# A change to a kernel

A Trainium2 kernel in raw Bass for eight cores. Each change is traced through the code before it is run; then its result is given, and at the end why.

## The inputs

From the reference program:

~~~python
kernel_name = 'mk_seq_postln_d1_jaxref_1024_c6b7c8'
~~~

The reference program's inputs, by name, type and shape, before any split over the cores:

~~~text
L0_attn_x: float32 [8, 2048, 1024]
L0_attn_Wq: float32 [1024, 1024]
L0_attn_bq: float32 [1024]
L0_attn_Wk: float32 [1024, 1024]
L0_attn_bk: float32 [1024]
L0_attn_Wv: float32 [1024, 1024]
L0_attn_bv: float32 [1024]
L0_attn_Wo: float32 [1024, 1024]
L0_attn_bo: float32 [1024]
L0_attn_Wrf: float32 [1, 16, 64, 64]
L0_ffn_base_W: float32 [1024, 1024]
L0_ffn_base_b: float32 [1024]
L0_ffn_disc_mu: float32 [8, 1024]
L0_ffn_disc_sigma: float32 [8, 1024]
L0_ffn_down_W: float32 [8, 1024, 64]
L0_ffn_down_b: float32 [8, 64]
L0_ffn_up_W: float32 [8, 64, 1024]
L0_ffn_up_b: float32 [8, 1024]
L0_ffn_conv_W: float32 [8, 1024, 1024]
L0_ffn_conv_b: float32 [8, 1024]
~~~

## The kernel

This version passes the check below. Parts that the changes do not touch are left out, as marked.

~~~python
from contextlib import ExitStack
import numpy as np
import concourse.bass as bass
import concourse.mybir as mybir
from concourse.bass_utils import run_bass_kernel_spmd
F32 = mybir.dt.float32
BF16 = mybir.dt.bfloat16
AF = mybir.ActivationFunctionType
ALU = mybir.AluOpType
AX = mybir.AxisListType
NCORES = 8
L = 2048
D = 1024
C = 8
LT = 16
E = 8
EPS_ATTN = 1e-6
EPS_LN = 1e-5
W3_H = 0
W3_MSEL = 2048
W3_WD = 3072
W3_WU = 3584
W3_CB = 4104
W3_BB = 3072
Y_MSTAT = 3072
Y_MCOLS = 3312
Y_LTERM = 3328
Y_DISC = 3456
Y_MTMP = 3648
S_EX = 1
S_T = 2
S_DEN = 3
S_LN = 4
S_WO = 7
S_ADD = 8
S_RS = 9
S_AP = 10
S_X2T = 11
NSTEP = S_X2T + 31
NST = 6
HELD = (6, 7, 8)
LAST = [6, 7, 8, 0, 9, 1, 10, 2, 11, 3, 12, 13, 4, 14, 15, 5]
PART = (3, 7, 11, 14, 15)
BSTEP = [33, 34, 35, 36, 37, 38, 39, 40]
def build_program():
    nc = bass.Bass("TRN2", target_bir_lowering=False)
    def din(name, shape, dt=F32):
        return nc.dram_tensor(name, shape, dt, kind="ExternalInput").ap()
# ... lines 49 to 69 left out
    out = nc.dram_tensor("out", [L, D], F32, kind="ExternalOutput").ap()
    out_t = out.rearrange("(t p) d -> t p d", p=128)
    with ExitStack() as ctx:
        def sb(name, shape, dt=BF16):
            return ctx.enter_context(nc.sbuf_tensor(name, shape, dt))
        def pst(name):
            return ctx.enter_context(nc.psum_tensor(name, [128, 512], F32))
        xt = sb("xt", [128, 16384])
        xr = sb("xr", [128, 16384])
        ekr = sb("ekr", [128, 16384])
        w1 = sb("w1", [128, 8192])
        w2 = sb("w2", [128, 8192])
        w3 = sb("w3", [128, 8192])
        w4 = sb("w4", [128, 8192])
        yt = sb("yt", [128, 8192])
        gt = sb("gt", [128, 8192])
        kring = sb("kring", [128, 3072])
        nring = sb("nring", [128, 1024])
# ... lines 88 to 95 left out
        dcol = sb("dcol", [128, 24], F32)
        dbf = sb("dbf", [128, 16])
        dprow = sb("dprow", [1, 128])
# ... lines 99 to 118 left out
        bias = ekr.bitcast(F32)[:, 4352:5376]
        bqw = gt[:, 4096:6144].rearrange("p (k c m) -> p k c m", k=2, c=C)
        pb = [pst(f"pb{i}") for i in range(8)]
        pbb = [p.bitcast(BF16) for p in pb]
        def sem(name):
            return ctx.enter_context(nc.semaphore(name))
# ... lines 125 to 144 left out
        y_mm = sem("y_mm")
# ... lines 146 to 148 left out
        n_mm = sem("n_mm")
        g_mm = sem("g_mm")
# ... lines 151 to 164 left out
        y_ev = sem("y_ev")
        g_eva = sem("g_eva")
# ... lines 167 to 177 left out
        v_eps = sem("v_eps")
        v_nz = sem("v_nz")
        k2_sq = sem("k2_sq")
        acc_r = sem("acc_r")
# ... lines 182 to 184 left out
        dblk_ev = sem("dblk_ev")
        nt_ev = sem("nt_ev")
        g_evv = sem("g_evv")
        v_disc = sem("v_disc")
        b_col = sem("b_col")
        a_ev = sem("a_ev")
        b_ev = sem("b_ev")
        mx_rd = sem("mx_rd")
        sub_ad = sem("sub_ad")
# ... lines 194 to 210 left out
        nmb = sem("nmb")
        phn = sem("phn")
        g_hone = sem("g_hone")
        def kt(i):
            return kring[:, (i % 3) * 512:(i % 3) * 512 + 512]
        def k2(i):
            return kring[:, 1536 + (i % 3) * 512:2048 + (i % 3) * 512]
        def lnd(i):
            return kring.bitcast(F32)[:, (i % 2) * 512:(i % 2) * 512 + 512]
        def rd(i):
            return kring[:, 2048 + (i % 2) * 512:2560 + (i % 2) * 512]
        def phi(i):
            return ekr[:, (i % 8) * 512:(i % 8) * 512 + 512]
        def eqr(i):
            return ekr[:, 4096 + (i % 3) * 512:4608 + (i % 3) * 512]
        def subr(i):
            return ekr.bitcast(F32)[:, 2816 + (i % 3) * 512:3328 + (i % 3) * 512]
        def mxn(i):
            return mx[:, (i % 3) * 8:(i % 3) * 8 + 8]
        def dblk(c):
            return nring[:, c * 128:c * 128 + 128]
        def w0(c):
            return w0pb[:, c * 128:c * 128 + 128]
        def x2t(lt, kc):
            b = (lt // 4) * 4096 + kc * 512 + (lt % 4) * 128
            return xt[:, b:b + 128]
        G_EVA = [2, 3, 5, 6, 8, 9, 11, 12]
        G_EVV = [0, 1, 1, 2, 2, 3, 3, 4]
        def x2t_wait(e, lt):
            e.wait_ge(d_x2[lt % 2], 16 * (lt // 2 + 1))
            if lt >= 1:
                e.wait_ge(d_x2[(lt - 1) % 2], 16 * ((lt - 1) // 2 + 1))
        def ek4(i):
            ltb, c = divmod(i, 8)
            e = ekr[:, ltb * 4096:ltb * 4096 + 4096].rearrange("p (j f) -> p j f", j=4)
            return e[:, :, c * 128:c * 128 + 128]
        def lns(lt):
            return lnst[:, (lt % 4) * 20:(lt % 4) * 20 + 20]
        blk = ctx.enter_context(nc.Block())
        @blk.tensor
        def _(t):
            for i in range(33):
                if i < 32:
# ... lines 254 to 260 left out
                    for kc in range(C):
                        if i == 0 and kc % 2 == 0:
                            t.wait_ge(d_x0[kc // 2], 16)
                        mm = t.matmul(pb[i % 2][:, 0:512],
                                      w1[:, c * 1024 + kc * 128:c * 1024 + kc * 128 + 128],
                                      xt[:, ltb * 4096 + kc * 512:ltb * 4096 + kc * 512 + 512],
                                      start=(kc == 0), stop=(kc == C - 1))
                    mm.then_inc(k_mm, 1)
                if i >= 1:
                    n = i - 1
# ... lines 271 to 275 left out
                    for j in range(4):
                        o = pb[2 + n % 2][:, j * 128:j * 128 + 128]
                        t.matmul(o, kt(n)[:, j * 128:j * 128 + 128], w0(n % 8), start=True,
                                 stop=False)
                        mm = t.matmul(o, k2(n)[:, j * 128:j * 128 + 128], negmask_s[:],
                                      start=False, stop=True)
                    mm.then_inc(ek_mm, 1)
            t.wait_ge(ek_ex, 32)
            for g in range(16):
                half, kc = divmod(g, 8)
                if g >= 4:
                    t.wait_ge(y_ev, g - 3)
                for lt in range(LT):
                    if g == 0 and lt % 4 == 0:
                        t.wait_ge(d_xr[lt // 4], 16)
                    mm = t.matmul(pb[g % 4][:, 0:512],
                                  xr[:, lt * 1024 + kc * 128:lt * 1024 + kc * 128 + 128],
                                  ekr[:, lt * 1024 + half * 512:lt * 1024 + half * 512 + 512],
                                  start=(lt == 0), stop=(lt == LT - 1))
                mm.then_inc(y_mm, 1)
                if g == 1:
                    t.wait_ge(acc_a, 24)
                    t.wait_ge(d_const, 80)
                    for c in range(C):
                        mm = t.matmul(pb[4][:, c:c + 1], acc[:, c * 128:c * 128 + 128],
                                      onesf_s[:, 0:1], start=True, stop=True)
                    mm.then_inc(dcol_mm, 1)
                if g == 3:
                    t.wait_ge(d_ch, 1)
                    t.matmul(pb[5][:, 0:8], blk1_s[:], dcol[:, 0:8], start=True,
                             stop=True).then_inc(z_mm, 1)
                if g == 5:
                    t.wait_ge(d_ch, 5)
                    t.wait_ge(d_ident, 16)
                    for c in range(C):
                        t.matmul(pb[6 + c // 4][0:1, (c % 4) * 128:(c % 4) * 128 + 128],
                                 dbf[:, c:c + 1], identb_s[:], start=True, stop=True)
                    t.matmul(pb[4][0:1, 128:256], dbf[:, 8:9], identb_s[:], start=True,
                             stop=True).then_inc(drow_mm, 1)
                if g >= 8:
                    for i in (2 * g - 16, 2 * g - 15):
# ... lines 317 to 320 left out
                        if i >= 2:
                            t.wait_ge(a_ev, i - 1)
                        for j in range(4):
                            wb = (qh * 4 + j) * 1024 + qk * 128
                            mm = t.matmul(pb[6 + i % 2][:, j * 128:j * 128 + 128],
                                          w2[:, wb:wb + 128], w0(qh * 4 + j), start=True,
                                          stop=True)
                        mm.then_inc(a_mm, 1)
            t.wait_ge(b_col, 2)
            for c in range(C):
                o = pb[4 + c // 4][:, (c % 4) * 128:(c % 4) * 128 + 128]
                t.matmul(o, bqw[:, 0, c, :], w0(c), start=True, stop=False)
                mm = t.matmul(o, bqw[:, 1, c, :], w0(c), start=False, stop=True)
            mm.then_inc(b_mm, 1)
            t.wait_ge(d_wv, 16)
            t.wait_ge(d_wo, 16)
            t.wait_ge(d_rows, 16)
            t.wait_ge(drow_ev, 1)
            t.wait_ge(y_ev, 16)
            for s in range(C + 2):
                if s < C:
                    nb = pb[(0, 1, 6)[s % 3]]
                    if s == 2:
                        t.wait_ge(a_ev, 15)
                    if s >= 3:
                        t.wait_ge(nt_ev, s - 2)
                    for kc in range(C):
                        b = kc * 1024 + s * 128
                        t.matmul(nb[:, 0:128], w3[:, b:b + 128], yt[:, b:b + 128],
                                 start=(kc == 0), stop=False)
                    t.matmul(nb[:, 0:128], kring[0:1, s * 128:s * 128 + 128],
                             kring[0:1, 2048 + s * 128:2176 + s * 128],
                             start=False, stop=True).then_inc(n_mm, 1)
                if s >= 2:
                    c = s - 2
                    t.wait_ge(nt_ev, c + 1)
                    if c == 1:
                        t.wait_ge(b_ev, 1)
                    if c >= 2:
                        t.wait_ge(g_eva, G_EVA[c - 2])
                        if c % 2 == 1:
                            t.wait_ge(g_evv, G_EVV[c - 2])
                    for half in range(2):
                        o = pb[2 + 2 * (c % 2) + half][:, 0:512]
                        mm = t.matmul(o, nring[:, c * 128:c * 128 + 128],
                                      w4[:, c * 1024 + half * 512:c * 1024 + half * 512 + 512],
                                      start=True, stop=(c > 0))
                        if c == 0:
                            mm = t.matmul(o, dprow[:],
                                          kring[0:1, 1024 + half * 512:1536 + half * 512],
                                          start=False, stop=True)
                        mm.then_inc(g_mm, 1)
            def base(lt, oh, bank, alone):
                for kc in range(C):
                    wb = kc * 1024 + oh * 512
                    mm = t.matmul(bank[:, 0:512], x2t(lt, kc), w2[:, wb:wb + 512],
                                  start=(kc == 0), stop=(alone and kc == C - 1))
                return mm
            def base_aside(lt, oh, bank):
                x2t_wait(t, lt)
                base(lt, oh, bank, True).then_inc(base_mm, 1)
            for g in range(NSTEP):
                n = g
                if n < 32:
                    lt, half = divmod(n, 2)
                    if n == 0:
                        t.wait_ge(a_ev, 16)
                        t.wait_ge(nt_ev, 8)
                    if n >= 2:
                        t.wait_ge(s_ad, n - 1)
                    for kc in range(C):
                        wb = kc * 1024 + half * 512
                        mm = t.matmul(pb[n % 2][:, 0:512], x2t(lt, kc), w1[:, wb:wb + 512],
                                      start=(kc == 0), stop=(kc == C - 1))
                    mm.then_inc(s_mm, 1)
                n = g - S_WO
                if 0 <= n < 32:
                    lt, half = divmod(n, 2)
                    t.wait_ge(phn, 2 * lt + 2)
                    if n == 0:
                        t.wait_ge(g_eva, 12)
                        t.wait_ge(g_evv, 4)
                    if n >= 2:
                        t.wait_ge(res_ad, n - 1)
                    for c in range(C):
                        mm = t.matmul(pb[5 + half][:, 0:512],
                                      phi(2 * lt + c // 4)[:, (c % 4) * 128:(c % 4) * 128 + 128],
                                      gt[:, c * 1024 + half * 512:c * 1024 + half * 512 + 512],
                                      start=(c == 0), stop=(c == C - 1))
                    mm.then_inc(wo_mm, 1)
                if g in BSTEP:
                    i = BSTEP.index(g)
                    if i == 0:
                        t.wait_ge(d_wbase, 16)
                        t.wait_ge(s_ad, 32)
                    if i >= 2:
                        t.wait_ge(st_ad, i - 1)
                    base_aside(i // 2, i % 2, pb[i % 2])
                n = g - S_DEN
                if 0 <= n < 32:
                    if n == 0:
                        t.wait_ge(dblk_ev, 1)
                    t.wait_ge(d_t[n % 3], 16 * (n // 3 + 1))
                    if n >= 1:
                        t.wait_ge(den_ln, n)
                    for j in range(4):
                        mm = t.matmul(pb[4][:, j * 128:j * 128 + 128], dblk((n % 2) * 4 + j),
                                      phi(n)[:, j * 128:j * 128 + 128], start=True, stop=True)
                    mm.then_inc(den_mm, 1)
                if g == NSTEP - 1:
                    base_aside(4, 0, pb[2])
            def held(i, oh):
                base(HELD[i], oh, pb[2 * i + oh], False)
            base_aside(4, 1, pb[3])
            t.wait_ge(den_ln, 32)
            base_aside(5, 0, pb[4])
            t.wait_ge(res_ad, 32)
            base_aside(5, 1, pb[5])
            t.wait_ge(st_ad, 8)
            held(0, 0)
            t.wait_ge(l_ch, 4)
            t.matmul(pb[6][:, 0:8], onesf_s[:], lsum[:, 0:8], start=True,
                     stop=True).then_inc(loss_mm, 1)
            held(0, 1)
            t.wait_ge(st_ad, 10)
# ... lines 446 to 450 left out
            for ltb in range(4):
                if ltb >= 2:
                    t.wait_ge(h_ev, ltb - 1)
                for kc in range(C):
                    mm = t.matmul(pb[6 + ltb % 2][0:64, 0:512],
                                  w3[:, W3_WD + kc * 64:W3_WD + kc * 64 + 64],
                                  xt[:, ltb * 4096 + kc * 512:ltb * 4096 + kc * 512 + 512],
                                  start=(kc == 0), stop=(kc == C - 1))
                mm.then_inc(h_mm, 1)
            t.wait_ge(st_ad, 12)
            held(2, 0)
# ... lines 462 to 464 left out
            for kc in range(C):
                if kc % 2 == 0:
                    t.wait_ge(d_wct[kc // 2], 16)
                for oh in range(2):
                    mm = t.matmul(pb[6 + oh][0:65, 0:512],
                                  w3[:, W3_WU + kc * 65:W3_WU + kc * 65 + 65],
                                  wc[:, kc * 1024 + oh * 512:kc * 1024 + oh * 512 + 512],
                                  start=(kc == 0), stop=(kc == C - 1))
            mm.then_inc(m_mm, 1)
            for i, lt in enumerate(LAST):
                if i >= 4:
                    t.wait_ge(o_ap, i - 3)
                for oh in range(2):
                    bank = pb[2 * (i % 4) + oh]
                    if lt >= NST:
                        if lt not in HELD:
                            base(lt, oh, bank, False)
                        t.matmul(bank[:, 0:512], identb_s[:],
                                 xr[:, lt * 1024 + oh * 512:lt * 1024 + oh * 512 + 512],
                                 start=False, stop=False)
                    if i == 0 and oh == 0:
                        t.wait_ge(m_ev, 1)
                        t.wait_ge(mb_ad, 1)
                        t.wait_ge(g_hone, 1)
                    mm = t.matmul(bank[:, 0:512], w3[0:65, W3_H + lt * 128:W3_H + lt * 128 + 128],
                                  w3[0:65, W3_MSEL + oh * 512:W3_MSEL + oh * 512 + 512],
                                  start=(lt < NST), stop=True)
                mm.then_inc(out_mm, 1)
        @blk.scalar
        def _(a):
            a.preload_act_table_set("natural_log_exp_and_others")
            a.wait_ge(d_const, 80)
            for i in range(33):
                if i < 32:
                    a.wait_ge(k_mm, i + 1)
                    if i >= 3:
                        a.wait_ge(ek_mm, i - 2)
                    a.activation(kt(i), pb[i % 2][:, 0:512], AF.Identity,
                                 bias=smallsb[:, 8 + i % 8:9 + i % 8], scale=1.0).then_inc(k_ev, 1)
                if i >= 1:
                    n = i - 1
                    a.wait_ge(ek_mm, n + 1)
                    a.activation(ek4(n), pb[2 + n % 2][:].rearrange("p (j f) -> p j f", j=4),
                                 AF.Exp, bias=0.0, scale=1.0).then_inc(ek_ex, 1)
            for g in range(16):
                half, kc = divmod(g, 8)
                a.wait_ge(y_mm, g + 1)
                a.activation(yt[:, kc * 1024 + half * 512:kc * 1024 + half * 512 + 512],
                             pb[g % 4][:, 0:512], AF.Identity, bias=0.0,
                             scale=1.0).then_inc(y_ev, 1)
            a.wait_ge(b_mm, 1)
            for half in range(2):
                x = a.activation(bias[:, half * 512:half * 512 + 512], pb[4 + half][:, 0:512],
                                 AF.Identity, bias=0.0, scale=1.0)
            x.then_inc(b_ev, 1)
            for c in range(C):
                for half in range(2 - c % 2):
                    a.wait_ge(g_mm, 2 * c + half + 1)
                    a.activation(gt[:, c * 1024 + half * 512:c * 1024 + half * 512 + 512],
                                 pb[2 + 2 * (c % 2) + half][:, 0:512], AF.Identity, bias=0.0,
                                 scale=1.0).then_inc(g_eva, 1)
            a.wait_ge(v_eps, 1)
            for g in range(NSTEP):
                n = g - S_LN
                if 0 <= n < 32:
                    a.wait_ge(den_mm, n + 1)
                    a.activation(lnd(n), pb[4][:, 0:512], AF.Ln, bias=0.0,
                                 scale=1.0).then_inc(den_ln, 1)
                    a.wait_ge(den_ln, n + 1)
                    if n >= 2:
                        a.wait_ge(phn, n - 1)
                    a.activation(rd(n), lnd(n), AF.Exp, bias=0.0, scale=-1.0).then_inc(rden, 1)
                n = g - S_EX
                if 0 <= n < 32:
                    a.wait_ge(sub_ad, n + 1)
                    if n >= 3:
                        a.wait_ge(d_t[n % 3], 16 * (n // 3))
                    a.activation(eqr(n), subr(n), AF.Exp, bias=0.0, scale=1.0).then_inc(eq_ex, 1)
                lt, odd = divmod(g - S_AP, 2)
                if 0 <= lt < LT and odd == 0:
                    ls = lns(lt)
                    a.wait_ge(nma, lt + 1)
                    a.activation(xr[:, lt * 1024:lt * 1024 + 512], zst[lt % 3][:, 0:512],
                                 AF.Identity, bias=ls[:, 16:17], scale=ls[:, 15:16])
                    a.activation(xr[:, lt * 1024 + 512:lt * 1024 + 1024],
                                 zst[lt % 3][:, 512:1024], AF.Identity, bias=ls[:, 16:17],
                                 scale=ls[:, 15:16]).then_inc(x2_ap, 1)
                lt, odd = divmod(g - S_RS, 2)
                if 0 <= lt < LT and odd == 0:
                    ls = lns(lt)
                    a.wait_ge(aga, lt + 1)
                    a.activation(ls[:, 14:15], ls[:, 13:14], AF.Ln, bias=epscol[:],
                                 scale=1.0).then_inc(lna, 1)
                    a.wait_ge(lna, lt + 1)
                    a.activation(ls[:, 15:16], ls[:, 14:15], AF.Exp, bias=0.0,
                                 scale=-0.5).then_inc(rsa, 1)
            a.wait_ge(v_bd, 3)
            for ltb in range(4):
                a.wait_ge(h_mm, ltb + 1)
                a.activation(w3[0:64, W3_H + ltb * 512:W3_H + ltb * 512 + 512],
                             pb[6 + ltb % 2][0:64, 0:512], AF.Relu, bias=bdcol[:],
                             scale=1.0).then_inc(h_ev, 1)
            a.wait_ge(m_mm, 1)
            a.activation(w3[0:64, W3_MSEL:W3_MSEL + 512], pb[6][0:64, 0:512], AF.Identity,
                         bias=0.0, scale=1.0)
            a.activation(w3[0:64, W3_MSEL + 512:W3_MSEL + 1024], pb[7][0:64, 0:512],
                         AF.Identity, bias=0.0, scale=1.0).then_inc(m_ev, 1)
            for s in range(LT + 1):
                if s >= 1:
# ... lines 574 to 578 left out
                    for oh in range(2):
                        x = a.activation(zst[i % 3][:, oh * 512:oh * 512 + 512],
                                         pb[2 * (i % 4) + oh][:, 0:512], AF.Identity,
                                         bias=ls[:, 16:17], scale=ls[:, 15:16])
                    x.then_inc(o_ap, 1)
                if s < LT:
                    ls = lns(s)
                    a.wait_ge(agb, s + 1)
                    a.activation(ls[:, 14:15], ls[:, 13:14], AF.Ln, bias=epscol[:],
                                 scale=1.0).then_inc(lnb, 1)
                    a.wait_ge(lnb, s + 1)
                    a.activation(ls[:, 15:16], ls[:, 14:15], AF.Exp, bias=0.0,
                                 scale=-0.5).then_inc(rsb, 1)
        @blk.vector
        def _(v):
            v.memset(epscol[:], EPS_LN).then_inc(v_eps, 1)
            v.memset(nring[:], 0.0).then_inc(v_nz, 1)
            v.wait_ge(d_const, 80)
            bq = smallsb[:, 0:8].unsqueeze(2).to_broadcast([128, 8, 128])
# ... lines 598 to 621 left out
            v.wait_ge(dcol_mm, 1)
            v.tensor_copy(dcol[:, 0:8], pb[4][:, 0:8]).then_inc(d_ch, 1)
            v.wait_ge(z_mm, 1)
            v.reciprocal(dcol[:, 8:16], pb[5][:, 0:8]).then_inc(d_ch, 1)
            v.wait_ge(d_ch, 2)
            v.tensor_mul(dcol[:, 16:24], dcol[:, 0:8], dcol[:, 8:16]).then_inc(d_ch, 1)
            v.wait_ge(d_ch, 3)
            v.tensor_scalar(dcol[:, 16:24], dcol[:, 16:24], EPS_ATTN, None,
                            ALU.add).then_inc(d_ch, 1)
            v.wait_ge(d_ch, 4)
            v.tensor_copy(dbf[:, 0:8], dcol[:, 0:8])
            v.tensor_copy(dbf[:, 8:16], dcol[:, 16:24]).then_inc(d_ch, 1)
            v.wait_ge(drow_mm, 1)
            v.tensor_copy(kring[0:1, 2048:2560], pb[6][0:1, 0:512])
            v.tensor_copy(kring[0:1, 2560:3072], pb[7][0:1, 0:512])
            v.tensor_scalar(dprow[:], pb[4][0:1, 128:256], 0.5, None,
                            ALU.mult).then_inc(drow_ev, 1)
            for i in range(16):
                v.wait_ge(a_mm, i + 1)
                v.tensor_copy(w1[:, i * 512:i * 512 + 512], pb[6 + i % 2][:, 0:512]).then_inc(a_ev, 1)
            for s in range(C + 2):
                if s < C:
                    c = s
                    nb = pb[(0, 1, 6)[s % 3]]
                    if c == 0:
                        v.wait_ge(v_nz, 1)
                    v.wait_ge(n_mm, c + 1)
                    v.tensor_scalar(nring[0:64, c * 128:c * 128 + 64], nb[0:64, 0:64],
                                    dcol[0:64, 8 + c:9 + c], None, ALU.mult)
                    v.tensor_scalar(nring[64:128, c * 128 + 64:c * 128 + 128],
                                    nb[64:128, 64:128], dcol[64:128, 8 + c:9 + c], None,
                                    ALU.mult).then_inc(nt_ev, 1)
                if s >= 2 and s % 2 == 1:
                    c = s - 2
                    v.wait_ge(g_mm, 2 * c + 2)
                    v.tensor_copy(gt[:, c * 1024 + 512:c * 1024 + 1024],
                                  pb[5][:, 0:512]).then_inc(g_evv, 1)
            v.wait_ge(g_mm, 16)
            for c in range(C):
                x = v.tensor_scalar(dblk(c), blk1_s[:], dcol[:, 16 + c:17 + c], None, ALU.mult)
            x.then_inc(dblk_ev, 1)
            def loss_weights():
                v.wait_ge(d_const, 80)
                mu3 = smallsb[:, 16:80].rearrange("p (c e) -> p c e", c=C)
                sg3 = smallsb[:, 80:144].rearrange("p (c e) -> p c e", c=C)
                mi3 = mtmp.rearrange("p (c e) -> p c e", c=C)
                v.tensor_mul(iv3[:, :, 0, :], sg3, sg3).then_inc(v_disc, 1)
                v.wait_ge(v_disc, 1)
                v.reciprocal(iv3[:, :, 0, :], iv3[:, :, 0, :]).then_inc(v_disc, 1)
                v.wait_ge(v_disc, 2)
                v.tensor_mul(mi3, mu3, iv3[:, :, 0, :]).then_inc(v_disc, 1)
                v.wait_ge(v_disc, 3)
                v.tensor_mul(iv3[:, :, 2, :], mu3, mi3).then_inc(v_disc, 1)
                v.tensor_scalar(iv3[:, :, 1, :], mi3, -2.0 / 1024.0, None, ALU.mult)
                v.wait_ge(v_disc, 4)
                v.tensor_scalar(iv3[:, :, 0, :], iv3[:, :, 0, :], 1.0 / 1024.0, None, ALU.mult)
                v.tensor_reduce(lsum[:, 8:16], iv3[:, :, 2, :].rearrange("p c e -> p e c"), AX.X,
                                ALU.add).then_inc(v_disc, 1)
                v.wait_ge(v_disc, 5)
                v.tensor_scalar(lsum[:, 8:16], lsum[:, 8:16], 1.0 / 1024.0, None,
                                ALU.mult).then_inc(v_disc, 1)
            iv3 = discw.rearrange("p (c k e) -> p c k e", c=C, k=3)
            def half_aside(i, b):
                lt, oh = divmod(i, 2)
                v.wait_ge(base_mm, i + 1)
                v.tensor_add(zf[lt][:, oh * 512:oh * 512 + 512], pb[b][:, 0:512],
                             xr[:, lt * 1024 + oh * 512:lt * 1024 + oh * 512 + 512]
                             ).then_inc(st_ad, 1)
            def moment(c, q):
                lo = PART[q - 1] + 1 if q else 0
                b = (lo // 4) * 4096 + c * 512 + (lo % 4) * 128
                x2t_wait(v, PART[q])
                v.bn_stats(mstat[:, c * 30 + q * 6:c * 30 + q * 6 + 6],
                           xt[:, b:b + (PART[q] + 1 - lo) * 128]).then_inc(mst_bn, 1)
            pending = []
            for g in range(NSTEP):
                lt, odd = divmod(g - S_AP, 2)
                if 0 <= lt < LT and odd == 0:
                    ls = lns(lt)
                    v.wait_ge(rsa, lt + 1)
                    v.scalar_tensor_tensor(ls[:, 16:17], ls[:, 12:13], -1.0, ls[:, 15:16],
                                           ALU.mult, ALU.mult).then_inc(nma, 1)
                n = g - S_ADD
                if 0 <= n < 32:
                    lt, half = divmod(n, 2)
                    z = zst[lt % 3][:, half * 512:half * 512 + 512]
                    ls = lns(lt)
                    v.wait_ge(wo_mm, n + 1)
                    if lt >= 3:
                        v.wait_ge(x2_ap, lt - 2)
                    v.tensor_add(z, pb[5 + half][:, 0:512],
                                 xr[:, lt * 1024 + half * 512:lt * 1024 + half * 512 + 512]
                                 ).then_inc(res_ad, 1)
                    v.wait_ge(res_ad, n + 1)
                    v.bn_stats(ls[:, half * 6:half * 6 + 6], z).then_inc(bna, 1)
                    if half == 1:
                        v.wait_ge(bna, n + 1)
                        v.bn_aggr(ls[:, 12:14], ls[:, 0:12]).then_inc(aga, 1)
                n = g
                if n < 32:
                    v.wait_ge(s_mm, n + 1)
                    if n == 0:
                        v.wait_ge(b_ev, 1)
                    if n >= 3:
                        v.wait_ge(eq_ex, n - 2)
                    v.tensor_add(subr(n), pb[n % 2][:, 0:512],
                                 bias[:, (n % 2) * 512:(n % 2) * 512 + 512]).then_inc(s_ad, 1)
                    v.wait_ge(s_ad, n + 1)
                    v.tensor_reduce(mxn(n), subr(n).rearrange("p (h f) -> p h f", h=8), AX.X,
                                    ALU.max, negate=True).then_inc(mx_rd, 1)
                if g == 2:
                    loss_weights()
                lt, odd = divmod(g - S_X2T - 1, 2)
                if 0 <= lt < LT and odd == 0:
                    if lt in PART:
                        pending.extend((c, PART.index(lt)) for c in range(C))
                n = len(pending) if g >= NSTEP - 1 else 1
                for c, q in pending[:n]:
                    moment(c, q)
                del pending[:n]
                if g - 1 in BSTEP:
                    half_aside(BSTEP.index(g - 1), BSTEP.index(g - 1) % 2)
            for c in range(C):
                moment(c, len(PART) - 1)
            v.wait_ge(mst_bn, 40)
            for c in range(C):
# ... lines 748 to 768 left out
            v.wait_ge(e_ch, 1)
            v.tensor_scalar(pick[:, 8:16], pb[6][:, 0:8], pick[:, 0:1], None,
                            ALU.is_equal).then_inc(e_ch, 1)
            v.wait_ge(e_ch, 2)
            v.scalar_tensor_tensor(pick[:, 16:24], pick[:, 8:16], -8.0, eidx_s[:], ALU.mult,
                                   ALU.add).then_inc(e_ch, 1)
            v.wait_ge(e_ch, 3)
            v.tensor_reduce(pick[:, 24:25], pick[:, 16:24], AX.X, ALU.min).then_inc(e_ch, 1)
            v.wait_ge(e_ch, 4)
            v.tensor_scalar(rowidx[:], pick[:, 24:25], 128.0, pidx_s[:], ALU.mult, ALU.add)
            v.tensor_copy(expidx[:], pick[:, 24:25]).then_inc(v_idx, 1)
            v.tensor_scalar(pick[0:64, 0:8], pick[0:64, 16:24], pick[0:64, 24:25], None,
                            ALU.is_equal).then_inc(v_bd, 1)
            v.wait_ge(v_bd, 1)
# ... lines 783 to 789 left out
            v.wait_ge(d_bb, 16)
            v.tensor_add(bb, bb, w3[64:65, W3_CB:W3_CB + 1024]).then_inc(v_cb, 1)
            v.wait_ge(m_mm, 1)
            v.wait_ge(v_cb, 1)
# ... lines 794 to 798 left out
            for s in range(LT + 1):
# ... lines 800 to 809 left out
                if s >= 1:
# ... lines 811 to 813 left out
                    v.scalar_tensor_tensor(ls[:, 16:17], ls[:, 12:13], -1.0, ls[:, 15:16],
                                           ALU.mult, ALU.mult).then_inc(nmb, 1)
                if s < LT:
                    ls = lns(s)
# ... lines 818 to 826 left out
        def _(sp):
            for dst, ext in ((smallsb, smalls), (onesf_s, onesf), (blk1_s, blk1),
                             (pidx_s, pidx), (eidx_s, eidx)):
                sp.dma_start(dst[:], ext).then_inc(d_const, 16)
            sp.wait_ge(n_mm, 8)
            sp.dma_start(bb, rows3[0:1, 2048:3072]).then_inc(d_bb, 16)
            for g in range(NSTEP):
# ... lines 834 to 840 left out
                lt, odd = divmod(g - S_X2T, 2)
                if 0 <= lt < LT and odd == 0:
                    sp.wait_ge(x2_ap, lt + 1)
                    if lt >= 2:
# ... lines 845 to 856 left out
        def _(g):
# ... lines 858 to 865 left out
                            ).then_inc(d_wk[i], 16)
            for i in range(1, 4):
                g.dma_start(xt[:, i * 4096:(i + 1) * 4096], xT[:, i * 4096:(i + 1) * 4096]
                            ).then_inc(d_xt[i - 1], 16)
            g.dma_start(identb_s[:], identb).then_inc(d_ident, 16)
            for i in range(4):
                g.dma_start(xr[:, i * 4096:(i + 1) * 4096].rearrange("p (t d) -> p t d", t=4),
                            xtok_t[:, i * 4:(i + 1) * 4, :]).then_inc(d_xr[i], 16)
            g.dma_start(w2[:], wq).then_inc(d_wq, 16)
            g.dma_start(w3[:], wv).then_inc(d_wv, 16)
            g.dma_start(w4[:], wo).then_inc(d_wo, 16)
            g.wait_ge(ek_mm, 32)
            g.dma_start(kring[0:1, 0:2048], rows3[0:1, 0:2048]).then_inc(d_rows, 16)
            g.wait_ge(a_mm, 16)
            g.dma_start(w2[:], wbase).then_inc(d_wbase, 16)
            g.wait_ge(n_mm, 8)
            g.memset(w3[64:65, W3_H:W3_H + 2048], 1.0).then_inc(g_hone, 1)
            g.wait_ge(g_hone, 1)
            for s in range(32 + S_LN):
                if s < 32:
                    s3 = subr(s).rearrange("p (h f) -> p h f", h=8)
                    g.wait_ge(mx_rd, s + 1)
                    g.tensor_add(s3, s3, mxn(s).unsqueeze(2).to_broadcast([128, 8, 64])
                                 ).then_inc(sub_ad, 1)
                n = s - S_LN
                if n >= 0:
                    g.wait_ge(rden, n + 1)
                    g.tensor_mul(phi(n), phi(n), rd(n)).then_inc(phn, 1)
            by_row = bass.IndirectOffsetOnAxis(ap=rowidx[:, 0:1], axis=0)
            g.wait_ge(wo_mm, 32)
            g.wait_ge(v_idx, 1)
            g.indirect_dma_start(w3[:, W3_WD:W3_WD + 512], None, downw, by_row
                                 ).then_inc(d_wd, 16)
            g.indirect_dma_start(w3[:, W3_WU:W3_WU + 520], None, wuaug, by_row
                                 ).then_inc(d_wu, 16)
            for i in range(4):
                g.indirect_dma_start(wc[:, i * 2048:(i + 1) * 2048], None, wct[i],
                                     by_row).then_inc(d_wct[i], 16)
            g.indirect_dma_start(w3[:, W3_CB:W3_CB + 1024], None, convb,
                                 bass.IndirectOffsetOnAxis(ap=expidx[:, 0:1], axis=0)
                                 ).then_inc(d_cb, 16)
    return nc
def _chunkT(wT):
    m = wT.shape[1]
    return np.ascontiguousarray(
        wT.reshape(8, 128, m).transpose(1, 0, 2).reshape(128, 8 * m))
def prep_inputs(inp):
# ... lines 913 to 940 left out
    aug = np.concatenate([upW.transpose(0, 2, 1),
                          upb[:, :, None]], axis=2)
    shared["wuaug"] = np.ascontiguousarray(
        aug.reshape(8, 8, 128, 65).transpose(0, 2, 1, 3).reshape(1024, 520))
# ... lines 945 to 973 left out
    shared["eidx"] = np.tile(np.arange(8, 16, dtype=f32), (128, 1))
# ... lines 975 to 986 left out
def kernel(**inputs):
    in_maps = prep_inputs(inputs)
    nc = build_program()
    res = run_bass_kernel_spmd(nc, in_maps, core_ids=list(range(NCORES)))
    return np.stack([np.asarray(r["out"], np.float32) for r in res.results], axis=0)
~~~

## The check

Each version is built for the chip and then run in the instruction-level simulator with its race detector on. The run must end, and the outputs must be finite and agree with the reference within bounds. A version can fail by a data race, a semaphore race, a deadlock, NaN or inf, wrong values, a read of memory that it has not written, or a refusal by the build. The simulator fills memory that was never written with NaN and refuses most reads of bytes that still belong to an earlier tile.

## Change 1, to the kernel above

~~~diff
--- before.py
+++ after.py
@@ -228,14 +228,12 @@
         def mxn(i):
             return mx[:, (i % 3) * 8:(i % 3) * 8 + 8]
         def dblk(c):
-            return nring[:, c * 128:c * 128 + 128]
+            return ekr[:, 10752 + c * 128:10880 + c * 128]
         def w0(c):
             return w0pb[:, c * 128:c * 128 + 128]
         def x2t(lt, kc):
             b = (lt // 4) * 4096 + kc * 512 + (lt % 4) * 128
             return xt[:, b:b + 128]
-        G_EVA = [2, 3, 5, 6, 8, 9, 11, 12]
-        G_EVV = [0, 1, 1, 2, 2, 3, 3, 4]
         def x2t_wait(e, lt):
             e.wait_ge(d_x2[lt % 2], 16 * (lt // 2 + 1))
             if lt >= 1:
@@ -336,40 +334,35 @@
             t.wait_ge(d_wo, 16)
             t.wait_ge(d_rows, 16)
             t.wait_ge(drow_ev, 1)
-            t.wait_ge(y_ev, 16)
-            for s in range(C + 2):
-                if s < C:
-                    nb = pb[(0, 1, 6)[s % 3]]
-                    if s == 2:
-                        t.wait_ge(a_ev, 15)
-                    if s >= 3:
-                        t.wait_ge(nt_ev, s - 2)
-                    for kc in range(C):
-                        b = kc * 1024 + s * 128
-                        t.matmul(nb[:, 0:128], w3[:, b:b + 128], yt[:, b:b + 128],
-                                 start=(kc == 0), stop=False)
-                    t.matmul(nb[:, 0:128], kring[0:1, s * 128:s * 128 + 128],
-                             kring[0:1, 2048 + s * 128:2176 + s * 128],
-                             start=False, stop=True).then_inc(n_mm, 1)
-                if s >= 2:
-                    c = s - 2
-                    t.wait_ge(nt_ev, c + 1)
-                    if c == 1:
-                        t.wait_ge(b_ev, 1)
-                    if c >= 2:
-                        t.wait_ge(g_eva, G_EVA[c - 2])
-                        if c % 2 == 1:
-                            t.wait_ge(g_evv, G_EVV[c - 2])
-                    for half in range(2):
-                        o = pb[2 + 2 * (c % 2) + half][:, 0:512]
-                        mm = t.matmul(o, nring[:, c * 128:c * 128 + 128],
-                                      w4[:, c * 1024 + half * 512:c * 1024 + half * 512 + 512],
-                                      start=True, stop=(c > 0))
-                        if c == 0:
-                            mm = t.matmul(o, dprow[:],
-                                          kring[0:1, 1024 + half * 512:1536 + half * 512],
-                                          start=False, stop=True)
-                        mm.then_inc(g_mm, 1)
+            def fold_n(c):
+                nb = pb[6 + c % 2]
+                if c == 0:
+                    t.wait_ge(y_ev, 16)
+                    t.wait_ge(a_ev, 16)
+                if c >= 2:
+                    t.wait_ge(nt_ev, c - 1)
+                for kc in range(C):
+                    b = kc * 1024 + c * 128
+                    t.matmul(nb[:, 0:128], w3[:, b:b + 128], yt[:, b:b + 128],
+                             start=(kc == 0), stop=False)
+                t.matmul(nb[:, 0:128], kring[0:1, c * 128:c * 128 + 128],
+                         kring[0:1, 2048 + c * 128:2176 + c * 128],
+                         start=False, stop=True).then_inc(n_mm, 1)
+            def fold_g(c):
+                t.wait_ge(nt_ev, c + 1)
+                if c >= 1:
+                    t.wait_ge(g_eva, c)
+                    t.wait_ge(g_evv, c)
+                for half in range(2):
+                    o = pb[2 + half][:, 0:512]
+                    mm = t.matmul(o, nring[:, c * 128:c * 128 + 128],
+                                  w4[:, c * 1024 + half * 512:c * 1024 + half * 512 + 512],
+                                  start=True, stop=(c > 0))
+                    if c == 0:
+                        mm = t.matmul(o, dprow[:],
+                                      kring[0:1, 1024 + half * 512:1536 + half * 512],
+                                      start=False, stop=True)
+                    mm.then_inc(g_mm, 1)
             def base(lt, oh, bank, alone):
                 for kc in range(C):
                     wb = kc * 1024 + oh * 512
@@ -385,7 +378,7 @@
                     lt, half = divmod(n, 2)
                     if n == 0:
                         t.wait_ge(a_ev, 16)
-                        t.wait_ge(nt_ev, 8)
+                        t.wait_ge(y_ev, 14)
                     if n >= 2:
                         t.wait_ge(s_ad, n - 1)
                     for kc in range(C):
@@ -393,13 +386,21 @@
                         mm = t.matmul(pb[n % 2][:, 0:512], x2t(lt, kc), w1[:, wb:wb + 512],
                                       start=(kc == 0), stop=(kc == C - 1))
                     mm.then_inc(s_mm, 1)
+                if g < 4:
+                    fold_n(2 * g)
+                if 1 <= g <= 4:
+                    fold_g(2 * g - 2)
+                if g < 4:
+                    fold_n(2 * g + 1)
+                if 1 <= g <= 4:
+                    fold_g(2 * g - 1)
                 n = g - S_WO
                 if 0 <= n < 32:
                     lt, half = divmod(n, 2)
                     t.wait_ge(phn, 2 * lt + 2)
                     if n == 0:
-                        t.wait_ge(g_eva, 12)
-                        t.wait_ge(g_evv, 4)
+                        t.wait_ge(g_eva, 8)
+                        t.wait_ge(g_evv, 8)
                     if n >= 2:
                         t.wait_ge(res_ad, n - 1)
                     for c in range(C):
@@ -420,6 +421,7 @@
                 if 0 <= n < 32:
                     if n == 0:
                         t.wait_ge(dblk_ev, 1)
+                        t.wait_ge(b_ev, 1)
                     t.wait_ge(d_t[n % 3], 16 * (n // 3 + 1))
                     if n >= 1:
                         t.wait_ge(den_ln, n)
@@ -517,14 +519,13 @@
                 x = a.activation(bias[:, half * 512:half * 512 + 512], pb[4 + half][:, 0:512],
                                  AF.Identity, bias=0.0, scale=1.0)
             x.then_inc(b_ev, 1)
-            for c in range(C):
-                for half in range(2 - c % 2):
-                    a.wait_ge(g_mm, 2 * c + half + 1)
-                    a.activation(gt[:, c * 1024 + half * 512:c * 1024 + half * 512 + 512],
-                                 pb[2 + 2 * (c % 2) + half][:, 0:512], AF.Identity, bias=0.0,
-                                 scale=1.0).then_inc(g_eva, 1)
             a.wait_ge(v_eps, 1)
             for g in range(NSTEP):
+                if 1 <= g <= 4:
+                    for c in (2 * g - 2, 2 * g - 1):
+                        a.wait_ge(g_mm, 2 * c + 1)
+                        a.activation(gt[:, c * 1024:c * 1024 + 512], pb[2][:, 0:512],
+                                     AF.Identity, bias=0.0, scale=1.0).then_inc(g_eva, 1)
                 n = g - S_LN
                 if 0 <= n < 32:
                     a.wait_ge(den_mm, n + 1)
@@ -639,24 +640,21 @@
             for i in range(16):
                 v.wait_ge(a_mm, i + 1)
                 v.tensor_copy(w1[:, i * 512:i * 512 + 512], pb[6 + i % 2][:, 0:512]).then_inc(a_ev, 1)
-            for s in range(C + 2):
-                if s < C:
-                    c = s
-                    nb = pb[(0, 1, 6)[s % 3]]
-                    if c == 0:
-                        v.wait_ge(v_nz, 1)
-                    v.wait_ge(n_mm, c + 1)
-                    v.tensor_scalar(nring[0:64, c * 128:c * 128 + 64], nb[0:64, 0:64],
-                                    dcol[0:64, 8 + c:9 + c], None, ALU.mult)
-                    v.tensor_scalar(nring[64:128, c * 128 + 64:c * 128 + 128],
-                                    nb[64:128, 64:128], dcol[64:128, 8 + c:9 + c], None,
-                                    ALU.mult).then_inc(nt_ev, 1)
-                if s >= 2 and s % 2 == 1:
-                    c = s - 2
-                    v.wait_ge(g_mm, 2 * c + 2)
-                    v.tensor_copy(gt[:, c * 1024 + 512:c * 1024 + 1024],
-                                  pb[5][:, 0:512]).then_inc(g_evv, 1)
-            v.wait_ge(g_mm, 16)
+            def scale_n(c):
+                nb = pb[6 + c % 2]
+                if c == 0:
+                    v.wait_ge(v_nz, 1)
+                v.wait_ge(n_mm, c + 1)
+                v.tensor_scalar(nring[0:64, c * 128:c * 128 + 64], nb[0:64, 0:64],
+                                dcol[0:64, 8 + c:9 + c], None, ALU.mult)
+                v.tensor_scalar(nring[64:128, c * 128 + 64:c * 128 + 128],
+                                nb[64:128, 64:128], dcol[64:128, 8 + c:9 + c], None,
+                                ALU.mult).then_inc(nt_ev, 1)
+            def take_g(c):
+                v.wait_ge(g_mm, 2 * c + 2)
+                v.tensor_copy(gt[:, c * 1024 + 512:c * 1024 + 1024], pb[3][:, 0:512]
+                              ).then_inc(g_evv, 1)
+            v.wait_ge(y_mm, 16)
             for c in range(C):
                 x = v.tensor_scalar(dblk(c), blk1_s[:], dcol[:, 16 + c:17 + c], None, ALU.mult)
             x.then_inc(dblk_ev, 1)
@@ -729,7 +727,15 @@
                     v.wait_ge(s_ad, n + 1)
                     v.tensor_reduce(mxn(n), subr(n).rearrange("p (h f) -> p h f", h=8), AX.X,
                                     ALU.max, negate=True).then_inc(mx_rd, 1)
-                if g == 2:
+                if g < 4:
+                    scale_n(2 * g)
+                if 1 <= g <= 4:
+                    take_g(2 * g - 2)
+                if g < 4:
+                    scale_n(2 * g + 1)
+                if 1 <= g <= 4:
+                    take_g(2 * g - 1)
+                if g == 5:
                     loss_weights()
                 lt, odd = divmod(g - S_X2T - 1, 2)
                 if 0 <= lt < LT and odd == 0:
~~~

### Trace

1. Diff hunks in order.
 - `dblk(c)` moves from `nring` to `ekr[:, 10752 + c * 128:...]`, covering 10752..11776. `G_EVA` and `G_EVV` go.
 - Tensor: the N/G loop before the step loop becomes `fold_n` (banks 6 and 7) and `fold_g` (banks 2 and 3).
 - Tensor, score step 0: `nt_ev` 8 becomes `y_ev` 14. The folds are called at g = 0..4.
 - Tensor, Wo step 0: waits become `g_eva` 8 and `g_evv` 8. Denominator step 0 gains `b_ev` 1.
 - Scalar: the `gt` evacuation moves into steps 1..4, first half only, from `pb[2]`.
 - Vector: `scale_n` and `take_g` replace the loop. The `dblk` write now follows `y_mm` 16 instead of `g_mm` 16.
 - Vector: the new calls sit in steps 0..4, and `loss_weights()` moves from g 2 to g 5.

2. Does the new `dblk` place overlap other `ekr` users? `phi` is 0..4096 and `eqr` 4096..5632. `subr` is fp32 2816..4352, so bf16 5632..8704. `bias` is fp32 4352..5376, so bf16 8704..10752. `dblk` begins exactly at 10752 and ends at 11776, inside 16384. The previous content, the exponentials, is last read by the Y matmuls, and `v.wait_ge(y_mm, 16)` precedes the write. The reader waits `dblk_ev` 1. Where `zst`, `zf` and `wc` live is left out, so overlap with those is not judged.

3. Banks 0 and 1 at score step 0: the last Y groups there are g = 12 (bank 0, `y_ev` 13) and g = 13 (bank 1, `y_ev` 14). The new `t.wait_ge(y_ev, 14)` covers both, and `a_ev` 16 covers `w1`.

4. Banks 6 and 7 in `fold_n`: the A products last used them, and c = 0 waits `a_ev` 16. The d rows there were read before `drow_ev`, waited just above. c = 2 reuses bank 6 after `nt_ev` 1, and c = 7 reuses bank 7 after `nt_ev` 6. Banks 2 and 3 in `fold_g`: Y groups 14 and 15 are evacuated by `y_ev` 16 in `fold_n(0)`; c >= 1 waits `g_eva` c and `g_evv` c, one increment per half. Banks 4 and 5 hold the bias; `b_ev` 1 at denominator step 0 (g = 3) precedes both bank 4's reuse and Wo's use of bank 5 at g = 7. Wo's use of bank 6 comes after `fold_g(7)` has waited `nt_ev` 8. No bank is shared without order.

5. Buffers with altered lifetimes. `kring` rows are read by `fold_n` up to g = 3 and by `fold_g(0)` at g = 1. `lnd(0)` overwrites them only after `den_mm` 1, which tensor issues after the g = 3 folds; the Trainium skill's tensor-engine page says matmuls complete in program order. `bqw` in `gt` 4096..6144 is read by the b products, earlier in that same order than any `g_mm` that releases a `gt` write. `yt` is read until `n_mm` 8, which vector has waited for by step 3, before `loss_weights()` at 5.

6. Waits tied to the moved work. Two queues hold `n_mm` 8 ahead of their step loops, unchanged: sync has `sp.wait_ge(n_mm, 8)` before the `bb` load, and GPSIMD has `g.wait_ge(n_mm, 8)` before the memset of `w3[64:65, ...]`. Formerly all eight `n_mm` increments came before score step 0. Now the eighth comes from `fold_n(7)` at tensor g = 3. Question: does anything needed to reach tensor g = 3 depend on GPSIMD's or sync's loop?

7. Step 0 by hand. Tensor issues score 0 (`s_mm` 1), `fold_n(0)` and `fold_n(1)`: `n_mm` 2. Vector does `s_ad` 1, `mx_rd` 1, `scale_n(0)` and `scale_n(1)`: `nt_ev` 2. Scalar at g = 0 has nothing to do. GPSIMD is at `n_mm` 8 with the value at 2.

8. Step 1. Tensor: score 1; `fold_n(2)` after `nt_ev` 1 (`n_mm` 3); `fold_g(0)` after `nt_ev` 1 (`g_mm` 2); `fold_n(3)` after `nt_ev` 2 (`n_mm` 4); `fold_g(1)` after `nt_ev` 2, `g_eva` 1, `g_evv` 1 (`g_mm` 4). Scalar: c = 0 after `g_mm` 1 gives `g_eva` 1, c = 1 after `g_mm` 3 gives `g_eva` 2. Vector: `scale_n(2)`, `take_g(0)`, `scale_n(3)`, `take_g(1)` give `nt_ev` 4 and `g_evv` 2. All of that is satisfiable.

9. Scalar then goes on in the same step: n = g - S_EX = 0, so `a.wait_ge(sub_ad, n + 1)` asks for `sub_ad` 1. The printed increment of `sub_ad` is the GPSIMD `g.tensor_add(s3, s3, ...)` inside `for s in range(32 + S_LN)`. That loop follows `g.wait_ge(n_mm, 8)` on the same queue. `n_mm` is 4 here, so scalar stays in step 1 until tensor has issued `fold_n(7)`.

10. Step 2 on tensor: score 2 needs `s_ad` 1. `fold_n(4)` needs `nt_ev` 3: `n_mm` 5. `fold_g(2)` needs `nt_ev` 3, `g_eva` 2, `g_evv` 2: all present, `g_mm` 6. `fold_n(5)` needs `nt_ev` 4: `n_mm` 6. `fold_g(3)` needs `g_eva` 3. The third `g_eva` increment is the activation for c = 2, placed at scalar g = 2, behind the `sub_ad` 1 wait of g = 1.

11. The cycle is closed: tensor at `fold_g(3)` waits `g_eva` 3; scalar at step 1 waits `sub_ad` 1; GPSIMD waits `n_mm` 8; `n_mm` is 6, and its next two increments come from `fold_n(6)` and `fold_n(7)` at tensor g = 3, behind `fold_g(3)`. Scalar, vector and GPSIMD queues are strict FIFO in the Trainium skill's tensor-engine page, and in tensor's queue only a weight load moves ahead of matmuls, so none can step past its wait. Vector does not help: in step 2 `take_g(3)` waits `g_mm` 8, which needs `fold_g(3)`.

12. Could `sub_ad` or `g_eva` come from elsewhere? The left-out GPSIMD lines 858 to 865 precede the loads and are followed by the printed `n_mm` wait and the loop. The scalar stream is printed in full up to this point, with `g_eva` incremented only in its step loop. No other path appears.

13. Weighing: placement, banks and buffer lifetimes checked above hold where printed. The dependency cycle of step 11 uses no timing and arises on every schedule, before any output is written. The forecast is a hang in which tensor, scalar, GPSIMD, vector and sync all stop in the first steps.

Verdict before the run: it deadlocks (chance of passing: 3 in 100).

### Result

The version deadlocked.

~~~text
DeadlockException: Deadlock detected!
simulate(): machine quiescent with 5 timeline(s) still parked — deadlock:
  Core 0: PE waits for ACT, ACT waits for PL, PL waits for PE.
  Core 0: PE is stuck at I-1166 (EventSemaphore, just before kernel.py:358): g_eva (Sem164) is 2 and must be >= 3. ACT I-2608 (Activation, kernel.py:527) would add 1, but comes 3 instructions after I-2605, where ACT is stuck; 5 more instructions would add to it.
  Core 0: ACT is stuck at I-2605 (EventSemaphore, just before kernel.py:543): sub_ad (Sem191) is 0 and must be >= 1. PL I-4375 (TensorTensor, kernel.py:894) would add 1, but comes 4 instructions after I-4371, where PL is stuck; 31 more instructions would add to it.
  Core 0: PL is stuck at I-4371 (EventSemaphore, just before kernel.py:888): n_mm (Sem144) is 6 and must be >= 8. PE I-1188 (Matmult, kernel.py:348) would add 1, but comes 22 instructions after I-1166, where PE is stuck; 1 more instruction would add to it.
  Core 0: SP is stuck at I-4169 (EventSemaphore, just before kernel.py:838): n_mm (Sem144) is 6 and must be >= 8. PE I-1188 (Matmult, kernel.py:348) would add 1, but comes 22 instructions after I-1166, where PE is stuck; 1 more instruction would add to it.
  Core 0: DVE is stuck at I-3440 (EventSemaphore, just before kernel.py:655): g_mm (Sem145) is 6 and must be >= 8. PE I-1168 (Matmult, kernel.py:358) would add 1, but comes 2 instructions after I-1166, where PE is stuck; 9 more instructions would add to it.
~~~

## Trying a fix

Step 11 found this cycle: the message has PE at `g_eva` 2 of 3, ACT at `sub_ad` 0 of 1, and PL at `n_mm` 6 of 8. Only the memset of the `wv` row needs PL's wait, so both must move behind the first subtractions.

~~~diff
--- before.py
+++ after.py
@@ -885,7 +885,4 @@
             g.wait_ge(a_mm, 16)
             g.dma_start(w2[:], wbase).then_inc(d_wbase, 16)
-            g.wait_ge(n_mm, 8)
-            g.memset(w3[64:65, W3_H:W3_H + 2048], 1.0).then_inc(g_hone, 1)
-            g.wait_ge(g_hone, 1)
             for s in range(32 + S_LN):
                 if s < 32:
@@ -895,4 +892,8 @@
                                  ).then_inc(sub_ad, 1)
                 n = s - S_LN
+                if n == 0:
+                    g.wait_ge(n_mm, 8)
+                    g.memset(w3[64:65, W3_H:W3_H + 2048], 1.0).then_inc(g_hone, 1)
+                    g.wait_ge(g_hone, 1)
                 if n >= 0:
                     g.wait_ge(rden, n + 1)
~~~

The additions for s = 0..4 now precede the `n_mm` 8 wait, while `fold_n(7)` needs only those of the first steps. The memset still follows every read of the `wv` row, and the output matmuls still wait `g_hone`. Sync may keep its wait, since nothing before `fold_n(7)` needs its transfers. The risk is a second fault hidden by the hang: `dblk` or another early write overlapping a buffer in a left-out line. The printed ranges and waits fit, so a pass is likely. Chance of passing: 84 in 100.

The patched version failed with a data race.

~~~text
RaceCondition: Serialization hazard (Pool instruction with Q7 core 4 writing SBUF partitions 64-79 then Pool instruction with Q7 core 0 writing SBUF partitions 64-79): the earlier instruction is Pool instruction #36 and engine Pool is only synchronized with Pool instructions through #33 when the current instruction issues; two Q7 cores both reading, or both writing, the same 16 SBUF partitions at the same time can corrupt data and hang the Pool engine (seen on trn2 hardware). Make the Pool engine wait for the earlier instruction's completion before it issues the current one.
Earlier instruction:
I-4380 :  PL TensorTensor out=[dt.float32@ekr_set+3328:[[8192, 128], [1, 512]]] in=[dt.float32@ekr_set+3328:[[8192, 128], [1, 512]], dt.float32@mx_set+8:[[24, 128], [1, 8], [0, 64]]] op=AluOpType.add  update:S[sub_ad]++1
Current instruction:
[cut]
~~~

### A second try, on top of the first

The first fault is gone: the run passes the cycle and reports a hazard that the first patch brought in. The memset starts at partition 64, so Q7 core 0 serves partitions 64-79. A `g.tensor_add` over all partitions leaves them to core 4. The Earlier instruction, #36, works on `ekr_set+3328` and `mx_set+8`, the places of s = 1 or 4; Pool is synchronized through #33, which fits s = 4, the addition just before the memset. The current instruction's text is cut. Waiting `n_mm` 8 does not cover that addition. In the kernel the memset preceded the whole loop. A repair can make Pool wait for its five additions, s = 0..4; with a wait on `sub_ad` at this place, `sub_ad` must reach `S_LN + 1`. The kept `g_hone` wait guards the multiplication behind it.

~~~diff
--- before.py
+++ after.py
@@ -894,4 +894,5 @@
                 if n == 0:
                     g.wait_ge(n_mm, 8)
+                    g.wait_ge(sub_ad, S_LN + 1)
                     g.memset(w3[64:65, W3_H:W3_H + 2048], 1.0).then_inc(g_hone, 1)
                     g.wait_ge(g_hone, 1)
~~~

All five increments of `sub_ad` come from additions already issued on Pool, so the wait ends and orders every earlier compute instruction there before the memset. The `g_hone` wait orders the memset before `g.tensor_mul`. No new cycle arises, since those additions need only `mx_rd` 5. What remains is a fault further on that this report hid, such as an overlap of `dblk` with a buffer in left-out lines; the printed ranges speak against it. Chance of passing: 86 in 100.

The patched version passed the check.

The run confirms that the deadlock and the Pool race are gone; the patched version was not run on a chip. The first patch cures the deadlock, as the additions that scalar needs no longer stand behind the `n_mm` wait; the second cures the race, as the `sub_ad` wait makes the additions complete before the memset. The first try's "both must move" is too strong: another order of the folds could also break the cycle. After GPSIMD's loop, behind a wait for `phn`, was another place, as the printed wait for `g_hone` stands at the outputs.

## Why change 1 failed

The rule comes from the code and the message: queues that take their instructions in order, and a closed cycle of waits. Before the change all eight `n_mm` increments and all twelve `g_eva` increments came ahead of the step loops, so neither depended on `sub_ad`. The Trainium skill's tensor-engine page has scalar and GPSIMD as strict FIFO and tensor's matmuls in program order, so a chip would hang too (not run).

The first patch brought in a second fault with its own rule. Consecutive Pool instructions are no barrier between Q7 cores, and the cores are counted from the operand's start partition. Ahead of the loop the memset had no addition before it, and its own wait for `g_hone` held back those that followed.

The trace in hindsight. Steps 9 to 11 decided the case and hold; the message shows their cycle. Step 6 had asked the right question about the queues that wait for all of `n_mm`. Step 10 leaves unsaid that `fold_g(3)` also waits for `g_evv` 3, which does not alter the cycle.

Step 2 left overlap with `zst`, `zf` and `wc` open because their placement is not printed. The deadlock does not settle that; the patched version, which leaves `dblk` in its new place, passed. Step 12 leaned on where the left-out GPSIMD lines stand, and the message's list of pending increments agrees.

To carry over. When increments move from before a loop into its steps, find every other queue that waits for one of the moved increments, and check whether the steps that produce it need, directly or through a third queue, anything that comes behind that wait. When a Pool instruction is moved, check which Q7 cores serve its partitions and those of its new neighbours.
